# Expert down-projection of the first feed-forward stage rewritten as three split F32R products, with the hidden activations held in PSUM

A Trainium2 kernel in raw Bass, reviewed for correctness before it was run.

## The reference

~~~python
import numpy as np
import jax
import jax.numpy as jnp
def _softmax(x, axis=-1):
    return jax.nn.softmax(x, axis=axis)
def _gelu(x):
    return jax.nn.gelu(x, approximate=True)
def _silu(x):
    return jax.nn.silu(x)
def _sigmoid(x):
    return jax.nn.sigmoid(x)
def _layernorm(x, axis=-1, eps=1e-05):
    m = jnp.mean(x, axis=axis, keepdims=True)
    v = jnp.var(x, axis=axis, keepdims=True)
    return (x - m) / jnp.sqrt(v + eps)
def _scatter_add(tgt, idx, src, axis=0):
    return tgt.at[idx].add(src)
def _segment_sum(src, seg, n):
    return jax.ops.segment_sum(src, seg, n)
kernel_name = 'mk_metaformer_d2_conv_nhwc512_r4_d45907'
def setup_inputs(seed: int=0):
    np.random.seed(seed)
    _w = jnp.asarray
    def _rec_inputs():
        import jax
        import jax.numpy as jnp
        _gk = jax.random.key(seed)
        x = -9.26e-05 + 0.9999 * jax.random.normal(jax.random.fold_in(_gk, 1), (8, 24, 24, 128), jnp.float32)
        return x
    x = _rec_inputs()
    def _L0_conv_setup():
        import jax, jax.numpy as jnp
        import numpy as np
        DIM = 128
        HID = 16
        MAX_LEN = 24
        key = jax.random.key(seed)
        ks = jax.random.split(key, 10)
        B, S = (8, 24)
        x = jax.random.normal(ks[0], (B, S, S, DIM), dtype=jnp.float32)
        s_in = 1.0 / np.sqrt(DIM)
        s_hid = 1.0 / np.sqrt(HID)
        return {'x': x, 'wq_w': jax.random.normal(ks[1], (HID, DIM), jnp.float32) * s_in, 'wq_b': jax.random.normal(ks[2], (HID,), jnp.float32) * 0.01, 'wk_w': jax.random.normal(ks[3], (HID, DIM), jnp.float32) * s_in, 'wk_b': jax.random.normal(ks[4], (HID,), jnp.float32) * 0.01, 'wv_w': jax.random.normal(ks[5], (HID, DIM), jnp.float32) * s_in, 'wv_b': jax.random.normal(ks[6], (HID,), jnp.float32) * 0.01, 'out_w': jax.random.normal(ks[7], (DIM, HID), jnp.float32) * s_hid, 'out_b': jax.random.normal(ks[8], (DIM,), jnp.float32) * 0.01, 'w_bias_table': jax.random.normal(ks[9], (MAX_LEN, MAX_LEN), jnp.float32) * 0.1}
    _L0_conv_all = _L0_conv_setup()
    _L0_conv_in = {k: v for k, v in _L0_conv_all.items() if k in ('wq_w', 'wq_b', 'wk_w', 'wk_b', 'wv_w', 'wv_b', 'out_w', 'out_b', 'w_bias_table')}
    del _L0_conv_all
    def _L0_ffn_setup():
        import jax, jax.numpy as jnp
        import numpy as np
        B, T, D = (4, 256, 128)
        E, TOP_K, H = (8, 2, 64)
        key = jax.random.key(seed)
        ks = jax.random.split(key, 8)
        s = 0.02
        return {'x': jax.random.normal(ks[0], (B, T, D), dtype=jnp.float32), 'router': jax.random.normal(ks[1], (D, E), dtype=jnp.float32) * s, 'shared_gate': jax.random.normal(ks[2], (D, H), dtype=jnp.float32) * s, 'shared_up': jax.random.normal(ks[3], (D, H), dtype=jnp.float32) * s, 'shared_down': jax.random.normal(ks[4], (H, D), dtype=jnp.float32) * s, 'W_gate': jax.random.normal(ks[5], (E, D, H), dtype=jnp.float32) * s, 'W_up': jax.random.normal(ks[6], (E, D, H), dtype=jnp.float32) * s, 'W_down': jax.random.normal(ks[7], (E, H, D), dtype=jnp.float32) * s}
    _L0_ffn_all = _L0_ffn_setup()
    _L0_ffn_in = {k: v for k, v in _L0_ffn_all.items() if k in ('router', 'shared_gate', 'shared_up', 'shared_down', 'W_gate', 'W_up', 'W_down')}
    del _L0_ffn_all
    def _L1_conv_setup():
        import jax, jax.numpy as jnp
        import numpy as np
        key = jax.random.key(seed)
        k1, k2, k3, k4, k5 = jax.random.split(key, 5)
        B, H, W, C = (4, 16, 16, 128)
        ratio = 8
        d = C // ratio
        x = jax.random.normal(k1, (B, H, W, C), dtype=jnp.float32)
        Wq = jax.random.normal(k2, (C, d), dtype=jnp.float32) * np.sqrt(2.0 / C)
        Wk = jax.random.normal(k3, (C, d), dtype=jnp.float32) * np.sqrt(2.0 / C)
        Wv = jax.random.normal(k4, (C, C), dtype=jnp.float32) * np.sqrt(2.0 / C)
        gamma = jax.random.normal(k5, (1,), dtype=jnp.float32)
        return {'x': x, 'Wq': Wq, 'Wk': Wk, 'Wv': Wv, 'gamma': gamma}
    _L1_conv_all = _L1_conv_setup()
    _L1_conv_in = {k: v for k, v in _L1_conv_all.items() if k in ('Wq', 'Wk', 'Wv', 'gamma')}
    del _L1_conv_all
    def _L1_ffn_setup():
        import jax, jax.numpy as jnp
        import numpy as np
        CAPACITY_FACTOR = 1.2
        key = jax.random.key(seed)
        k1, k2, k3 = jax.random.split(key, 3)
        B, S, D, E = (8, 1024, 128, 16)
        x = jax.random.normal(k1, (B, S, D), dtype=jnp.float32)
        switch_w = jax.random.normal(k2, (E, D), dtype=jnp.float32) * 0.02
        switch_b = jnp.zeros((E,), dtype=jnp.float32)
        expert_w = jax.random.normal(k3, (E, D, D), dtype=jnp.float32) * 0.02
        expert_b = jnp.zeros((E, D), dtype=jnp.float32)
        return {'x': x, 'switch_w': switch_w, 'switch_b': switch_b, 'expert_w': expert_w, 'expert_b': expert_b}
    _L1_ffn_all = _L1_ffn_setup()
    _L1_ffn_in = {k: v for k, v in _L1_ffn_all.items() if k in ('switch_w', 'switch_b', 'expert_w', 'expert_b')}
    del _L1_ffn_all
    return {'x': x, 'L0_conv_wq_w': _L0_conv_in['wq_w'], 'L0_conv_wq_b': _L0_conv_in['wq_b'], 'L0_conv_wk_w': _L0_conv_in['wk_w'], 'L0_conv_wk_b': _L0_conv_in['wk_b'], 'L0_conv_wv_w': _L0_conv_in['wv_w'], 'L0_conv_wv_b': _L0_conv_in['wv_b'], 'L0_conv_out_w': _L0_conv_in['out_w'], 'L0_conv_out_b': _L0_conv_in['out_b'], 'L0_conv_w_bias_table': _L0_conv_in['w_bias_table'], 'L0_ffn_router': _L0_ffn_in['router'], 'L0_ffn_shared_gate': _L0_ffn_in['shared_gate'], 'L0_ffn_shared_up': _L0_ffn_in['shared_up'], 'L0_ffn_shared_down': _L0_ffn_in['shared_down'], 'L0_ffn_W_gate': _L0_ffn_in['W_gate'], 'L0_ffn_W_up': _L0_ffn_in['W_up'], 'L0_ffn_W_down': _L0_ffn_in['W_down'], 'L1_conv_Wq': _L1_conv_in['Wq'], 'L1_conv_Wk': _L1_conv_in['Wk'], 'L1_conv_Wv': _L1_conv_in['Wv'], 'L1_conv_gamma': _L1_conv_in['gamma'], 'L1_ffn_switch_w': _L1_ffn_in['switch_w'], 'L1_ffn_switch_b': _L1_ffn_in['switch_b'], 'L1_ffn_expert_w': _L1_ffn_in['expert_w'], 'L1_ffn_expert_b': _L1_ffn_in['expert_b']}
def reference(x, L0_conv_wq_w, L0_conv_wq_b, L0_conv_wk_w, L0_conv_wk_b, L0_conv_wv_w, L0_conv_wv_b, L0_conv_out_w, L0_conv_out_b, L0_conv_w_bias_table, L0_ffn_router, L0_ffn_shared_gate, L0_ffn_shared_up, L0_ffn_shared_down, L0_ffn_W_gate, L0_ffn_W_up, L0_ffn_W_down, L1_conv_Wq, L1_conv_Wk, L1_conv_Wv, L1_conv_gamma, L1_ffn_switch_w, L1_ffn_switch_b, L1_ffn_expert_w, L1_ffn_expert_b):
    import jax
    import jax.numpy as jnp
    def _L0_conv_ref(x, wq_w, wq_b, wk_w, wk_b, wv_w, wv_b, out_w, out_b, w_bias_table):
        import jax, jax.numpy as jnp
        import numpy as np
        DIM = 128
        HID = 16
        MAX_LEN = 24
        B, H, W, C = x.shape
        q = jnp.einsum('bhwc,dc->bhwd', x, wq_w) + wq_b
        k = jnp.einsum('bhwc,dc->bhwd', x, wk_w) + wk_b
        v = jnp.einsum('bhwc,dc->bhwd', x, wv_w) + wv_b
        w_bias = w_bias_table[:H, :W]
        max_k = jnp.max(k, axis=0, keepdims=True)
        exp_k = jnp.exp(k - max_k)
        exp_w_bias = jnp.exp(w_bias)
        num = jnp.einsum('iw,bhwd->bhid', exp_w_bias, exp_k * v)
        den = jnp.einsum('iw,bhwd->bhid', exp_w_bias, exp_k)
        y = jax.nn.sigmoid(q) * num / den
        return jnp.einsum('bhwd,cd->bhwc', y, out_w) + out_b
    def _L0_ffn_ref(x, router, shared_gate, shared_up, shared_down, W_gate, W_up, W_down):
        import jax, jax.numpy as jnp
        import numpy as np
        B, T, D = (4, 256, 128)
        E, TOP_K, H = (8, 2, 64)
        b, t, d = x.shape
        n = b * t
        x_flat = x.reshape(n, d)
        shared_out = jax.nn.silu(x_flat @ shared_gate) * (x_flat @ shared_up) @ shared_down
        probs = jax.nn.softmax(x_flat @ router, axis=-1)
        topk_scores, topk_idx = jax.lax.top_k(probs, TOP_K)
        combine = jnp.zeros((n, E), dtype=x.dtype)
        combine = combine.at[jnp.arange(n)[:, None], topk_idx].set(topk_scores)
        gate = jax.nn.silu(jnp.einsum('nd,edh->enh', x_flat, W_gate))
        up = jnp.einsum('nd,edh->enh', x_flat, W_up)
        y = jnp.einsum('enh,ehd->end', gate * up, W_down)
        routed_out = jnp.einsum('ne,end->nd', combine, y)
        return (shared_out + routed_out).reshape(b, t, d)
    def _L1_conv_ref(x, Wq, Wk, Wv, gamma):
        import jax, jax.numpy as jnp
        import numpy as np
        B, H, W, C = x.shape
        N = H * W
        q = jnp.einsum('bhwc,cd->bhwd', x, Wq).reshape(B, N, -1)
        k = jnp.einsum('bhwc,cd->bhwd', x, Wk).reshape(B, N, -1)
        v = jnp.einsum('bhwc,cd->bhwd', x, Wv).reshape(B, N, C)
        energy = jnp.einsum('bid,bjd->bij', k, q)
        attn = jax.nn.softmax(energy, axis=-1)
        out = jnp.einsum('bij,bjc->bic', attn, v)
        out = out.reshape(B, H, W, C)
        return gamma * out
    def _L1_ffn_ref(x, switch_w, switch_b, expert_w, expert_b):
        import jax, jax.numpy as jnp
        import numpy as np
        CAPACITY_FACTOR = 1.2
        B, S, D = x.shape
        E = switch_w.shape[0]
        N = B * S
        xf = x.reshape(N, D)
        logits = xf @ switch_w.T + switch_b
        probs = jax.nn.softmax(logits, axis=-1)
        route_probs = jnp.max(probs, axis=-1)
        routes = jnp.argmax(probs, axis=-1)
        oh = jax.nn.one_hot(routes, E, dtype=jnp.int32)
        pos = jnp.take_along_axis(jnp.cumsum(oh, axis=0), routes[:, None], axis=1)[:, 0] - 1
        capacity = int(CAPACITY_FACTOR * N / E)
        keep = pos < capacity
        buf = jnp.zeros((E, capacity, D), dtype=xf.dtype).at[routes, pos].set(xf)
        y = jnp.einsum('ecd,efd->ecf', buf, expert_w) + expert_b[:, None, :]
        gathered = y[routes, jnp.minimum(pos, capacity - 1)]
        out = jnp.where(keep[:, None], gathered, xf) * route_probs[:, None]
        return out.reshape(B, S, D)
    def _gn(v, G=32, eps=1e-05):
        B_, H_, W_, C_ = v.shape
        g = v.reshape(B_, H_, W_, G, C_ // G)
        m = jnp.mean(g, axis=(1, 2, 4), keepdims=True)
        s = jnp.var(g, axis=(1, 2, 4), keepdims=True)
        return ((g - m) / jnp.sqrt(s + eps)).reshape(v.shape)
    def _ln_c(v, eps=1e-06):
        m = jnp.mean(v, axis=-1, keepdims=True)
        s = jnp.var(v, axis=-1, keepdims=True)
        return (v - m) / jnp.sqrt(s + eps)
    def _ln_t(v, eps=1e-05):
        m = jnp.mean(v, axis=-1, keepdims=True)
        s = jnp.var(v, axis=-1, keepdims=True)
        return (v - m) / jnp.sqrt(s + eps)
    def _to_tokens(v):
        B_, H_, W_, C_ = v.shape
        return v.reshape(B_, H_ * W_, C_)
    def _from_tokens(t, like):
        return t.reshape(like.shape)
    x = x + _L0_conv_ref(_ln_c(x), L0_conv_wq_w, L0_conv_wq_b, L0_conv_wk_w, L0_conv_wk_b, L0_conv_wv_w, L0_conv_wv_b, L0_conv_out_w, L0_conv_out_b, L0_conv_w_bias_table)
    t = _to_tokens(x)
    t = t + _L0_ffn_ref(_ln_t(t), L0_ffn_router, L0_ffn_shared_gate, L0_ffn_shared_up, L0_ffn_shared_down, L0_ffn_W_gate, L0_ffn_W_up, L0_ffn_W_down)
    x = _from_tokens(t, x)
    x = x + _L1_conv_ref(_ln_c(x), L1_conv_Wq, L1_conv_Wk, L1_conv_Wv, L1_conv_gamma)
    t = _to_tokens(x)
    t = t + _L1_ffn_ref(_ln_t(t), L1_ffn_switch_w, L1_ffn_switch_b, L1_ffn_expert_w, L1_ffn_expert_b)
    x = _from_tokens(t, x)
    return x
_drawn_inputs = setup_inputs
def setup_inputs(seed=0):
    import zlib
    import numpy as np
    out = dict(_drawn_inputs(seed))
    spreads = {'L1_ffn_switch_b': (0.0, 0.27), 'L1_ffn_expert_b': (0.0, 2.0)}
    factors = {'L0_conv_wq_b': 8.0,
     'L0_conv_wk_b': 64.0,
     'L0_conv_wv_b': 4.797,
     'L0_ffn_router': 8.0,
     'L0_ffn_shared_gate': 4.161,
     'L0_ffn_shared_up': 4.079,
     'L0_ffn_shared_down': 4.108,
     'L0_ffn_W_gate': 8.0,
     'L0_ffn_W_up': 8.0,
     'L0_ffn_W_down': 8.0,
     'L1_ffn_expert_w': 4.413}
    for name, (base, spread) in spreads.items():
        noise = np.random.default_rng([zlib.crc32(name.encode()), seed]).standard_normal(out[name].shape)
        drawn = base * np.exp(spread * noise) if base else spread * noise
        out[name] = jnp.asarray(drawn.astype(out[name].dtype))
    for name, factor in factors.items():
        out[name] = (out[name] * factor).astype(out[name].dtype)
    return out
~~~

## The kernel before

This version passed the check below.

Parts that the change does not touch are left out, as marked.

~~~python
from contextlib import ExitStack
import concourse.bass as bass
from concourse import mybir
F32 = mybir.dt.float32
F32R = mybir.dt.float32r
BF16 = mybir.dt.bfloat16
I32 = mybir.dt.int32
ALU = mybir.AluOpType
ACT = mybir.ActivationFunctionType
AX = mybir.AxisListType
B, S, C = 8, 24, 128
SS = S * S
N = B * SS
P = 128
NT = N // P
HID = 16
G96 = 4 * S
T96 = SS // G96
E2, H2 = 8, 64
NB2 = E2 // 2 + 1
E1 = 16
CAP = int(1.2 * N / E1)
SR = P
SLOTS = E1 * 3 * SR
GT = 9
CH = 3 * P
HALF = SS // 2
NB_SS = -(-SS // P)
EPS_C, EPS_T = 1e-6, 1e-5
K_ID, K_TRI, K_ONE, K_DIAG, K_SEL, K_SGN, K_PRI, K_EB = 0, 128, 256, 384, 480, 992, 994, 1026
K_N = K_EB + 16
K_COLS = K_N + NT
class Steps:
    def __init__(self, eng, sem):
        self.eng, self.sem, self.base, self.n = eng, sem, 0, 0
    def did(self, ins):
        ins.then_inc(self.sem, 1)
        self.n += 1
    def wait(self):
        self.eng.wait_ge(self.sem, self.base + self.n)
    def enter(self, i, per):
        self.start, self.per = self.base + self.n, per
# ... lines 43 to 46 left out
def metaformer_kernel(nc, A, out):
    ctx = ExitStack()
    with ctx:
        def sb(name, shape, dt=F32):
            return ctx.enter_context(nc.sbuf_tensor(name, shape, dt))
        early, early_sems = ExitStack(), []
        def sem(name):
            early_sems.append(early.enter_context(nc.semaphore(name)))
# ... lines 55 to 57 left out
        def late_sem(name):
            return ctx.enter_context(nc.semaphore(name))
        def late_sems(name, n=2):
            return [late_sem(f"{name}{j}") for j in range(n)]
        R = sb("R", [P, NT, C])
# ... lines 63 to 65 left out
        NG = NT // GT
# ... lines 67 to 75 left out
        psum = [ctx.enter_context(nc.psum_tensor(f"ps{j}", [P, 1024], F32)) for j in range(4)]
        bank = [psum[j // 2][:, (j % 2) * 512:(j % 2) * 512 + 512] for j in range(8)]
        slots = nc.dram_tensor("slots", [2 * SLOTS + N, C], F32, kind="Internal").ap()
        combine_w = nc.dram_tensor("combine_w", [E2, N], F32, kind="Internal").ap()
        def norm_stats(d, src, n, p, rows, eps, var_ok, mean=0.5):
            for t in range(n):
                ins = nc.vector.bn_stats(st[p][:rows, t, :], src[:, t, :])
            norm_moments(d, ins, n, p, rows, eps, var_ok, mean)
        def norm_moments(d, ins, n, p, rows, eps, var_ok, mean=0.5):
            moments(d, ins, st[p][:rows, 0:n, :], sm[p], n, rows, eps, var_ok, mean)
        def moments(d, ins, s, m, n, rows, eps, var_ok, mean):
            d.did(ins)
            d.wait()
            d.did(nc.vector.tensor_tensor(m[:rows, 1, :n], s[:, :, 1], s[:, :, 4], ALU.subtract))
            d.did(nc.vector.tensor_tensor(m[:rows, 0, :n], s[:, :, 1], s[:, :, 4], ALU.add))
            d.did(nc.vector.tensor_tensor(m[:rows, 2, :n], s[:, :, 2], s[:, :, 5], ALU.add))
            d.wait()
            d.did(nc.vector.tensor_tensor(m[:rows, 3, :n], m[:rows, 1, :n], m[:rows, 1, :n], ALU.mult))
            d.did(nc.vector.tensor_scalar(m[:rows, 4, :n], m[:rows, 0, :n], mean, None, ALU.mult))
            d.wait()
            d.did(nc.vector.scalar_tensor_tensor(m[:rows, 3, :n], m[:rows, 3, :n], C / 4.0, m[:rows, 2, :n],
                                                 ALU.mult, ALU.add))
            d.wait()
            nc.vector.tensor_scalar(m[:rows, 5, :n], m[:rows, 3, :n], 1.0 / C, eps,
                                    ALU.mult, ALU.add).then_inc(var_ok, 1)
        NORM_STEPS = 7
        def norm_rstd(n, p, rows, rstd_ok):
            nc.gpsimd.tensor_tensor(rstd[p][:rows, :n], sm[p][:rows, 5, :n], neg_half[:rows, :n],
                                    ALU.pow).then_inc(rstd_ok, 1)
        def norm_apply(src, n, p, rows, xn_ok):
            for t in range(n):
                ins = nc.vector.tensor_scalar(xn[p][:rows, t, :], src[:, t, :], sm[p][:rows, 4, t:t + 1],
                                              rstd[p][:rows, t:t + 1], ALU.subtract, ALU.mult)
            ins.then_inc(xn_ok, 1)
        wkvq = sb("wkvq", [C, 3 * HID])
        bkvq = sb("bkvq", [G96, T96 * 3 * HID])
        wo = sb("wo", [33, C])
        tabT = sb("tabT", [G96, S])
        Wmix = sb("Wmix", [G96, G96])
        wcol = 2 * NB2 * P - P
        wstage = sb("wstage", [C, wcol + 2 * C])
        gu_w = [sb(f"gu_w{h}", [C, wcol + 2 * C], F32R) for h in range(2)]
        wd = sb("wd", [P, NB2, C])
        rt2 = sb("rt2", [C, E2])
        rt1 = sb("rt1", [C, E1])
        rb1 = sb("rb1", [P, E1])
        gam = sb("gam", [P, 1])
        ew = sb("ew", [C, E1, C])
        eb = sb("eb", [P, E1, C])
        ebr = sb("ebr", [E1, C])
        W_QK, W_V = wcol, wcol + C
        ld = sem("ld")
        ld2 = sem("ld2")
        local = ExitStack()
        ctx.callback(local.close)
        def lsb(name, shape, dt=F32):
            return local.enter_context(nc.sbuf_tensor(name, shape, dt))
        kvq = lsb("kvq", [G96, B, T96, 3 * HID])
        stage1 = ExitStack()
        ctx.callback(stage1.close)
        xall = stage1.enter_context(nc.sbuf_tensor("xall", [G96, B * T96, C], F32))
        NB1 = B * T96
        st1 = stage1.enter_context(nc.sbuf_tensor("st1", [G96, NB1, 6], F32))
        sm1 = stage1.enter_context(nc.sbuf_tensor("sm1", [G96, 4, NB1], F32))
        rstd1 = stage1.enter_context(nc.sbuf_tensor("rstd1", [G96, NB1], F32))
        half1 = stage1.enter_context(nc.sbuf_tensor("half1", [G96, 2 * T96], F32))
        scaled = [stage1.enter_context(nc.sbuf_tensor(f"scaled{j}", [G96, T96 * 3 * HID], F32)) for j in range(2)]
        centre = stage1.enter_context(nc.sbuf_tensor("centre", [P, P], F32))
        wc = stage1.enter_context(nc.sbuf_tensor("wc", [C, 3 * HID], F32))
        xaT = [wide0[:, p * SS:(p + 1) * SS] for p in range(2)]
        KB = (4, 5, 6)
        xa_in = sems("xa_in", B)
        xaT_ps, xaT_ok, var_ok, rstd_ok, kvq_ps, scl_ok, kvq_ok, wc_ps, wc_ok, cen = (
            sem(n) for n in "xaT_ps xaT_ok var_ok rstd_ok kvq_ps scl_ok kvq_ok wc_ps wc_ok cen".split())
        dve1, msk = sem("dve1"), sem("msk")
        wo0 = sem("wo0")
# ... lines 152 to 154 left out
        with nc.Block() as block:
            @block.sync
            def _(sp):
                for b in range(B):
                    sp.dma_start(xall[:, T96 * b:T96 * (b + 1), :],
                                 A["x"][b].rearrange("(t r) w c -> (r w) t c", r=4)).then_inc(xa_in[b], 16)
                    if b == 0:
                        sp.dma_start(ident, A["konst"][:, K_ID:K_ID + P]).then_inc(ldi, 16)
                        sp.dma_start(wkvq[:], A["wkvq"]).then_inc(ldw, 16)
                    if b == 2:
                        sp.dma_start(bkvq[:], A["bkvq"].to_broadcast([G96, T96 * 3 * HID])).then_inc(ldb, 16)
                for k in range(4):
                    sp.dma_start(tabT[k * S:(k + 1) * S, :], A["tabT"]).then_inc(ldt, 16)
                sp.dma_start(konst[:, K_ID + P:], A["konst"][:, K_ID + P:]).then_inc(ldk, 16)
                sp.wait_ge(wo0, 1)
                sp.dma_start(wo[0:HID, :], A["woT"]).then_inc(ldo, 16)
# ... lines 171 to 272 left out
            def _(act):
                def copy1(b):
# ... lines 275 to 277 left out
                    nc.scalar.activation(xaT[b % 2].rearrange("c (h n) -> c h n", h=2),
                                         psum[b % 2][:].rearrange("c (h n) -> c h n", h=2)[:, :, :HALF],
                                         ACT.Copy).then_inc(xaT_ok, 1)
                copy1(0)
                act.wait_ge(wc_ps, 1)
                nc.scalar.activation(wc[:], bank[7][:, :3 * HID], ACT.Copy).then_inc(wc_ok, 1)
                for b in range(1, B):
                    copy1(b)
        stage1.close()
        TD = T96 * HID
# ... lines 288 to 297 left out
        TOK = (6, 7, 0, 1)
# ... lines 299 to 308 left out
        with nc.Block() as block:
            @block.vector
            def _(dve):
# ... lines 312 to 321 left out
                for h in range(2):
                    nc.vector.tensor_tensor(half(ek, h), kv4[:, 4 * h:4 * h + 4, :, 0, :],
                                            kx[:].unsqueeze(1).to_broadcast([G96, 4, T96, HID]),
                                            ALU.subtract).then_inc(ksub, 1)
                dve.wait_ge(eqs, 1)
                d.did(nc.vector.tensor_scalar(eq[:], eq[:], 1.0, None, ALU.add))
# ... lines 328 to 358 left out
            def _(act):
# ... lines 360 to 365 left out
                for h in range(2):
                    act.wait_ge(mix_ps, h + 1)
                    nc.scalar.activation(mt[:, 2 * h], bank[3 * h + 2][:TD, :CH], ACT.Copy).then_inc(qTs, 1)
                act.wait_ge(ones2, 1)
                for h in range(2):
# ... lines 371 to 376 left out
                    if h == 0:
                        act.wait_ge(lds, 16)
                        nc.scalar.activation(gu_w[0][:], wstage[:], ACT.Copy).then_inc(split_h, 1)
                for g in range(2):
                    act.wait_ge(nm3, g + 1)
# ... lines 382 to 396 left out
            def _(sp):
                sp.dma_start(wd[:, 0:NB2 - 1, :], A["wd"].rearrange("(k p) c -> p k c", p=P)).then_inc(ld2, 16)
                sp.dma_start(wd[0:H2, NB2 - 1, :], A["wd_s"]).then_inc(ld2, 16)
                sp.dma_start(rt2[:], A["rt2"]).then_inc(ld2, 16)
                sp.wait_ge(ones2, 1)
# ... lines 402 to 441 left out
        BEFORE = 2
        var5, rs5, xn5, dve5, k0 = (late_sem(n) for n in "var5 rs5 xn5 dve5 k0".split())
        V = [sb(f"V{p}", [P, NB_SS, C + 1]) for p in range(2)]
        Q = [sb(f"Q{p}", [97, NB_SS * P], F32R) for p in range(3)]
        K = [sb(f"K{p}", [97, NB_SS * P], F32R) for p in range(3)]
        carry = sb("carry", [P, 2, E1])
        lg2 = sb("lg2", [P, NT, E2])
        mx = [sb(f"mx{p}", [P, NB_SS - 1 + P]) for p in range(2)]
        pt_tiles = [wide0[:, p * NB_SS * NB_SS * P:(p + 1) * NB_SS * NB_SS * P].rearrange("j (k i) -> j k i", k=NB_SS)
                    for p in range(2)]
        nomax = sb("nomax", [33, SS])
        local = ExitStack()
        ctx.callback(local.close)
        xTH, xTL = wide1, wide2
        lm3, lg3 = sems("lm3"), sems("lg3")
        tr3, xt3, xl3 = (sem(n) for n in "tr3 xt3 xl3".split())
        dve3b, ex3, spl3, cps3, cH3, sl3, wz3 = (
            sem(n) for n in "dve3b ex3 spl3 cps3 cH3 sl3 wz3".split())
        cs, cin = sems("cs"), sems("cin")
        cT = lsb("cT", [E2, N])
        CB = [0, 1, 4, 5, 6, 7]
        TB = 4
        TH = NT // 2
        EARLY = TH // TB
        d8, ex8 = ([a[:, h * TH:(h + 1) * TH] for h in range(2)] for a in (
            lsb("d8", [P, NT, E2]), lsb("ex8", [P, NT, E2])))
        weights = lsb("weights", [P, NT, E2])
        w8 = [lsb(f"w8_{k}", [P, TH, E2]) for k in range(3)]
        col = [lsb(f"col{k}", [P, TH]) for k in range(2)]
        TOP2_STEPS = 15
        def wide(c):
            return c[:].unsqueeze(2).to_broadcast([P, TH, E2])
        def first_max(d, v, oh, tmp, m):
            pri = konst[:, K_PRI:K_PRI + E2].unsqueeze(1).to_broadcast([P, TH, E2])
            d.did(nc.vector.tensor_tensor(tmp[:], v, wide(m), ALU.is_equal))
            d.wait()
            d.did(nc.vector.tensor_tensor(tmp[:], tmp[:], pri, ALU.mult))
            d.wait()
            d.did(nc.vector.tensor_reduce(m[:], tmp[:], AX.X, ALU.max))
            d.wait()
            d.did(nc.vector.tensor_tensor(oh[:], tmp[:], wide(m), ALU.is_equal))
            d.wait()
        def choose(d, h):
            lg = lg2[:, h * TH:(h + 1) * TH, :]
            d.did(nc.vector.tensor_reduce(col[0][:], lg, AX.X, ALU.max))
            d.wait()
            nc.vector.tensor_tensor(d8[h], lg, wide(col[0]), ALU.subtract).then_inc(sl3, 1)
            first_max(d, lg, w8[0], w8[2], col[0])
            d.eng.wait_ge(sl3, h + 1)
            d.did(nc.vector.scalar_tensor_tensor(lg, w8[0][:], -1.0e30, d8[h], ALU.mult, ALU.add))
            d.wait()
# ... lines 493 to 496 left out
        def weigh(d, h):
            d.eng.wait_ge(ex3, h + 1)
            d.did(nc.vector.tensor_reduce(col[0][:], ex8[h], AX.X, ALU.add))
            d.wait()
# ... lines 501 to 503 left out
            nc.vector.tensor_tensor(weights[:, h * TH:(h + 1) * TH], w8[1][:], wide(col[1]),
                                    ALU.mult).then_inc(spl3, 1)
        cB = [pt_tiles[0][:, 0:E2 // 2, 0:CH], pt_tiles[1][:, 0:E2 // 2, P:P + CH]]
        def spread(sp, c):
            at = slice(CH * c, CH * (c + 1))
            by_half = combine_w[:, at].rearrange("(k two) n -> two k n", two=2)
            for half in range(2):
                sp.dma_start(cB[c % 2][H2 * half:H2 * (half + 1)],
                             by_half[half:half + 1].to_broadcast([H2, E2 // 2, CH])).then_inc(cin[c % 2], 16)
        with nc.Block() as block:
            @block.gpsimd
            def _(pool):
                nc.gpsimd.memset(wd[H2:P, NB2 - 1, :], 0.0).then_inc(wz3, 1)
            @block.vector
            def _(dve):
# ... lines 519 to 526 left out
                def low_halves3(g):
                    for u in range(3 * g, 3 * g + 3):
                        dve.wait_ge(xt3, u + 1)
                        at = slice(CH * u, CH * (u + 1))
                        nc.vector.tensor_tensor(xTL[:, at], bank[CB[u % 6]][:, :CH], xTH[:, at].bitcast(F32),
                                                ALU.subtract).then_inc(xl3, 1)
                def keep_logits(g):
                    u = 3 * g + 2
# ... lines 535 to 553 left out
            def _(act):
                for i in range(TRIPS3):
                    for u in range(6):
# ... lines 557 to 561 left out
                        nc.scalar.activation(xTH[:, slice(CH * (6 * i + u), CH * (6 * i + u + 1))], bank[CB[u]][:, :CH],
                                             ACT.Copy).then_inc(xt3, 1)
                act.wait_ge(sl3, 1)
                nc.scalar.activation(ex8[0], d8[0], ACT.Exp).then_inc(ex3, 1)
            @block.tensor
            def _(pe):
# ... lines 568 to 589 left out
        with nc.Block() as block:
            @block.vector
            def _(dve):
                d = Steps(dve, dve3b)
                d.n = TOP2_STEPS
                choose(d, 1)
                weigh(d, 1)
            @block.sync
            def _(sp):
                for j, (first, end) in enumerate(((0, EARLY), (EARLY, NT // TB))):
                    at = slice(first * TB * P, end * TB * P)
                    sp.wait_ge(cH3, end)
                    sp.dma_start(combine_w[:, at], cT[:, at]).then_inc(cs[j], 16)
                    if j == 0:
                        sp.wait_ge(cs[0], 16)
                        for c in range(2):
                            spread(sp, c)
                sp.wait_ge(cs[1], 16)
            @block.scalar
            def _(act):
                def high_weights(first, end):
                    for b in range(first, end):
                        act.wait_ge(cps3, b + 1)
                        nc.scalar.activation(cT[:, b * TB * P:(b + 1) * TB * P], bank[b % 8][:E2, :],
                                             ACT.Copy).then_inc(cH3, 1)
                high_weights(0, EARLY)
                act.wait_ge(sl3, 2)
                nc.scalar.activation(ex8[1], d8[1], ACT.Exp).then_inc(ex3, 1)
                high_weights(EARLY, NT // TB)
            @block.tensor
            def _(pe):
                for b in range(NT // TB):
                    if b == EARLY:
                        pe.wait_ge(spl3, 2)
                    if b >= 8:
                        pe.wait_ge(cH3, b - 7)
                    for t in range(TB):
                        last = nc.tensor.transpose(bank[b % 8][:E2, t * P:(t + 1) * P], weights[:, b * TB + t, :], ident)
                    last.then_inc(cps3, 1)
        s4 = [wstage[:, q * CH:(q + 1) * CH] for q in range(2)]
        t4 = [lsb(f"t4_{q}", [P, CH]) for q in range(2)]
        h4 = [lsb(f"h4_{q}", [P, CH]) for q in range(3)]
        y4 = [xTf[p][:] for p in range(2)]
        g_ps, u_ps, s_ok, t_ok, h_ok, dn, yS, zt, R_ok = (
            sem(n) for n in "g_ps u_ps s_ok t_ok h_ok dn yS zt R_ok".split())
        zrow = lsb("zrow", [P, 12, C])
        z4, zf4 = sem("z4"), sem("zf4")
        ZFILLS = SLOTS // (SR * 12) + NT // 12
        CHUNKS = N // CH
        UNITS = CHUNKS * NB2
        LAG = 3
        def shared(u):
            return u % NB2 == NB2 - 1
        def pair(u):
            return (NB2 - 1) * (u // NB2) + u % NB2
        def pair_unit(v):
            return v // (NB2 - 1) * NB2 + v % (NB2 - 1)
        def rows(u):
            return H2 if shared(u) else P
        with nc.Block() as block:
            @block.gpsimd
            def _(pool):
                z = Steps(pool, k0)
                firsts = [(K[q][:], 0.0) for q in range(3)] + [(Q[q][64:97, :], 0.0) for q in range(3)]
                firsts += [(Q[q][r:r + 1, :], -1.0) for q in range(3) for r in (64, 96)]
                firsts += [(Q[q][:, SS:], 0.0) for q in range(3)]
                firsts += [(V[p][64:P, NB_SS - 1, :C], 0.0) for p in range(2)]
                firsts += [(V[p][:, :, C:C + 1], 1.0) for p in range(2)] + [(carry[:], 0.0)]
                firsts += [(mx[p][:], 0.0) for p in range(2)] + [(nomax[:], 0.0)]
                firsts += [(pt_tiles[p][64:P, NB_SS - 1, :], 0.0) for p in range(2)]
                firsts += [(pt_tiles[0][:, :, SS:], 0.0), (pt_tiles[1][:, :, :P - SS % P], 0.0)]
                for u in range(UNITS):
                    if shared(u):
                        continue
                    v, c = pair(u), u // NB2
                    pool.wait_ge(cin[c % 2], 32 * (c // 2 + 1))
                    pool.wait_ge(s_ok, u + 1)
                    if v >= 2:
                        pool.wait_ge(h_ok, pair_unit(v - 2) + 1)
                    nc.gpsimd.tensor_tensor(t4[v % 2][:], cB[c % 2][:, u % NB2, :], s4[u % 2], ALU.mult).then_inc(t_ok, 1)
                    if v == 8:
                        nc.gpsimd.memset(zrow[:], 0.0).then_inc(z4, 1)
                    elif v > 8 and v - 9 < len(firsts):
                        ap, value = firsts[v - 9]
                        pool.wait_ge(t_ok, v + 1)
                        z.did(nc.gpsimd.memset(ap.bitcast(F32), value))
                        z.wait()
                assert len(firsts) <= 39
                z.wait()
                for g in range(BEFORE):
                    pool.wait_ge(var5, g + 1)
                    norm_rstd(GT, g, P, rs5)
            @block.sync
            def _(sp):
                for c in range(2, 4):
                    sp.wait_ge(t_ok, (NB2 - 1) * (c - 1))
                    spread(sp, c)
                sp.wait_ge(z4, 1)
                for c in range(4, CHUNKS):
                    sp.wait_ge(t_ok, (NB2 - 1) * (c - 1))
                    spread(sp, c)
                    for k in range(4 * (c - 4), min(4 * (c - 3), SLOTS // (SR * 12))):
                        sp.dma_start(slots[k * SR * 12:(k + 1) * SR * 12, :].rearrange("(p t) c -> p t c", t=12),
                                     zrow[:SR]).then_inc(zf4, 16)
                    if c - 8 in range(NT // 12):
                        first = SLOTS + (c - 8) * P * 12
                        sp.dma_start(slots[first:first + P * 12, :].rearrange("(p t) c -> p t c", t=12),
                                     zrow[:]).then_inc(zf4, 16)
                sp.wait_ge(zf4, 16 * ZFILLS)
            @block.tensor
            def _(pe):
                def product3(o, w, at):
                    nc.tensor.matmul(o, gu_w[0][:, w], xTH[:, at], start=True, stop=False)
                    nc.tensor.matmul(o, gu_w[0][:, w], xTL[:, at], start=False, stop=False)
                    return nc.tensor.matmul(o, gu_w[1][:, w], xTH[:, at], start=False, stop=True)
                def feed(u):
                    c, k = divmod(u, NB2)
                    tokens = slice(CH * c, CH * (c + 1))
                    if u >= 2:
                        pe.wait_ge(s_ok, u - 1)
                        if shared(u - 2):
                            pe.wait_ge(h_ok, u - 1)
                    product3(bank[u % 2][:, :CH], slice(2 * k * P, (2 * k + 1) * P), tokens).then_inc(g_ps, 1)
                    if not shared(u):
                        v = pair(u)
                        if v >= 3:
                            pe.wait_ge(h_ok, pair_unit(v - 3) + 1)
                        product3(bank[2 + v % 3][:, :CH], slice((2 * k + 1) * P, (2 * k + 2) * P), tokens).then_inc(u_ps, 1)
                def down(u):
                    c, k = divmod(u, NB2)
                    o, q = bank[5 + c % 2][:, :CH], u % 3
                    if k == 0 and c >= 2:
                        pe.wait_ge(yS, c - 1)
                    pe.wait_ge(h_ok, u + 1)
                    nc.tensor.matmul(o, wd[:, k, :], h4[q][:], start=k == 0, stop=k == NB2 - 1).then_inc(dn, 1)
                def back(c):
                    pe.wait_ge(yS, c + 1)
                    if c:
                        pe.wait_ge(R_ok, c)
                    for t in range(3):
                        last = nc.tensor.transpose(bank[7][:, t * P:(t + 1) * P], y4[c % 2][:, t * P:(t + 1) * P], ident)
                    last.then_inc(zt, 1)
                pe.wait_ge(wz3, 1)
                for u in range(UNITS + LAG):
                    if u < UNITS:
                        feed(u)
                    if u >= LAG:
                        down(u - LAG)
                    c, k = divmod(u - LAG - 1, NB2)
                    if k == 0 and c >= 1:
                        back(c - 1)
                back(CHUNKS - 1)
            @block.scalar
            def _(act):
                def silu(u):
                    act.wait_ge(g_ps, u + 1)
                    if u >= 2:
                        if shared(u - 2):
                            act.wait_ge(h_ok, u - 1)
                        else:
                            act.wait_ge(t_ok, pair(u - 2) + 1)
                    r = rows(u)
                    nc.scalar.activation(s4[u % 2][:r], bank[u % 2][:r, :CH], ACT.Silu).then_inc(s_ok, 1)
                def channels(c):
                    act.wait_ge(dn, NB2 * (c + 1))
                    if c >= 2:
                        act.wait_ge(zt, c - 1)
                    nc.scalar.activation(y4[c % 2], bank[5 + c % 2][:, :CH], ACT.Copy).then_inc(yS, 1)
                silu(0)
                for u in range(UNITS + LAG + 1):
                    if u + 1 < UNITS:
                        silu(u + 1)
                    c, k = divmod(u - LAG + 1, NB2)
                    if k == 0 and c >= 1:
                        channels(c - 1)
            @block.vector
            def _(dve):
                def hidden(u):
                    if u >= 3:
                        dve.wait_ge(dn, u - 2)
                    if shared(u):
                        dve.wait_ge(s_ok, u + 1)
                        nc.vector.tensor_tensor(h4[u % 3][:H2], bank[u % 2][H2:P, :CH], s4[u % 2][:H2], ALU.mult).then_inc(h_ok, 1)
                    else:
                        dve.wait_ge(u_ps, pair(u) + 1)
                        dve.wait_ge(t_ok, pair(u) + 1)
                        nc.vector.tensor_tensor(h4[u % 3][:], bank[2 + pair(u) % 3][:, :CH], t4[pair(u) % 2][:],
                                                ALU.mult).then_inc(h_ok, 1)
                def residual(c):
                    dve.wait_ge(zt, c + 1)
                    at = slice(3 * c, 3 * c + 3)
                    nc.vector.tensor_tensor(R[:, at, :], R[:, at, :], bank[7][:, :CH].rearrange("p (t c) -> p t c", c=C),
                                            ALU.add).then_inc(R_ok, 1)
                def ahead(u):
                    if u < 6:
                        g = u // 3
                        for t in range(3 * (u % 3), 3 * (u % 3) + 3):
                            ins = nc.vector.bn_stats(st[g][:, t, :], R[:, GT * g + t, :])
                        if u % 3 == 2:
                            norm_moments(f, ins, GT, g, P, EPS_C, var5)
                    elif u < 9:
                        if u == 6:
                            dve.wait_ge(rs5, 1)
                        for t in range(3 * (u - 6), 3 * (u - 6) + 3):
                            ins = nc.vector.tensor_scalar(xn[0][:, t, :], R[:, t, :], sm[0][:, 4, t:t + 1],
                                                          rstd[0][:, t:t + 1], ALU.subtract, ALU.mult)
                        if u == 8:
                            ins.then_inc(xn5, 1)
                f = Steps(dve, dve5)
                for u in range(UNITS + LAG + 2):
                    if u < UNITS:
                        hidden(u)
                    c, k = divmod(u - LAG - 2, NB2)
                    if k == 0 and c >= 1:
                        residual(c - 1)
                    if UNITS - 2 * NB2 <= u < UNITS:
                        if u == UNITS - 2 * NB2:
                            dve.wait_ge(R_ok, CHUNKS // 2)
                        ahead(u - UNITS + 2 * NB2)
                residual(CHUNKS - 1)
        local.close()
        GN = GT * P
        JB = [(k * P, min(P, SS - k * P)) for k in range(NB_SS)]
        PT = pt_tiles
        PT_AT = [0, P - SS % P]
        hT, lT = wide1, wide2
        SPLIT = 5
        gidx = sb("gidx", [P, NT], I32)
# ... lines 818 to 842 left out
        NBANK = 4
        TR_AT, YE_AT = (2, 3), (4, 5)
        ROUTED = NG - 1
        DENSE0 = GT * ROUTED
        GROUP = ((0, 9), (9, 18), (18, 31), (31, 36))
        FIRST2 = GROUP[2][0]
        TAIL = ((18, 21), (21, 24), (24, 27), (27, 31), (31, 34), (34, 36))
        TAIL_AT = (2, 3, 2, 3, 2, 3)
        SETS = ((27, 28), (29, 30), (31, 32), (33, 34, 35))
        STEPS = [(k, q) for k in range(len(SETS)) for q in range(4)]
# ... lines 853 to 864 left out
        NXE, NYE = 9, 6
# ... lines 866 to 888 left out
        out_t = out.rearrange("b h w c -> (b h w) c").rearrange("(t p) c -> p t c", p=P)
        def halves(ap, rows=P):
            return ap[:rows].rearrange("r (h n) -> r h n", h=2)[:, :, :HALF]
        def i_blocks(n):
# ... lines 893 to 925 left out
        with nc.Block() as block:
# ... lines 927 to 1009 left out
            def _(dve):
# ... lines 1011 to 1024 left out
                def stack(n):
# ... lines 1026 to 1028 left out
                    nc.vector.scalar_tensor_tensor(
                        sQK[n % 2][:].rearrange("r (h n) -> r h n", h=2), halves(psum[2]), konst[:, K_SGN + 1:K_SGN + 2],
                        sH[n % 2][:].bitcast(F32).rearrange("r (h n) -> r h n", h=2),
                        ALU.mult, ALU.subtract).then_inc(st_ok, 1)
                def low_row(n):
                    dve.wait_ge(mH, n + 1)
                    nc.vector.tensor_tensor(K[n % 3][96:97, :SS], psum[1][0:1, :SS], K[n % 3][64:65, :SS].bitcast(F32),
                                            ALU.subtract).then_inc(mL, 1)
                def attended(n, ks):
                    blocks = i_blocks(n)
# ... lines 1039 to 1051 left out
                def low_halves(n):
                    g, chunks = ahead(n)
                    for c in chunks:
                        dve.wait_ge(t_hi, 3 * g + c + 1)
                        at = slice(g * GN + c * CH, g * GN + (c + 1) * CH)
                        nc.vector.tensor_tensor(lT[:, at], bank[4 + c % 2][:, :CH], hT[:, at].bitcast(F32),
                                                ALU.subtract).then_inc(t_lo, 1)
                def add_bias(g, c):
                    dve.wait_ge(l_ps, 3 * g + c + 1)
# ... lines 1061 to 1068 left out
                def route_max(g):
# ... lines 1070 to 1076 left out
                    nc.vector.tensor_tensor(route("lx", g), route("lg", g), per_expert(c[:, 0], n),
                                            ALU.subtract).then_inc(d6, 1)
                    r.did(nc.vector.tensor_tensor(route("w1", g), route("lg", g), per_expert(c[:, 0], n), ALU.is_equal))
                def route_first(g):
# ... lines 1081 to 1137 left out
                def weigh_dense(g):
# ... lines 1139 to 1150 left out
                    nc.vector.tensor_tensor(drop_w[:, at], prob[:, first:GROUP[g][1]], c[:, 7, k:],
                                            ALU.subtract).then_inc(dw9, 1)
                d.base = BEFORE * NORM_STEPS
                nc.vector.tensor_copy(tri[:], konst[:, K_TRI:K_TRI + P]).then_inc(k6, 1)
                nc.vector.tensor_copy(ones[:], konst[:, K_ONE:K_ONE + P]).then_inc(k6, 1)
                low_halves(-3)
                for n in range(-2, B):
# ... lines 1158 to 1309 left out
            def _(act):
                def high_halves(n):
                    g, chunks = ahead(n)
                    for c in chunks:
                        act.wait_ge(t_ps, 3 * g + c + 1)
                        nc.scalar.activation(hT[:, g * GN + c * CH:g * GN + (c + 1) * CH], bank[4 + c % 2][:, :CH],
                                             ACT.Copy).then_inc(t_hi, 1)
                def router_copy(g, c):
                    act.wait_ge(l_tr, 3 * g + c + 1)
                    if 3 * g + c >= 2:
                        act.wait_ge(l_ps, 3 * g + c - 1)
                    nc.scalar.activation(router_in(g, c)[:], l_bank(g, c)[:, :CH], ACT.Copy).then_inc(l_xt, 1)
                def route_exp(g):
                    act.wait_ge(d6, g + 1)
                    nc.scalar.activation(route("lx", g), route("lx", g), ACT.Exp).then_inc(ex6, 1)
                for n in range(-3, B):
                    g = behind(n, 4)
                    for k in range(NB_SS):
# ... lines 1328 to 1335 left out
                        if k == 0 and 0 <= n + 2 < B:
# ... lines 1337 to 1339 left out
                            nc.scalar.activation(sH[n % 2][:].rearrange("r (h n) -> r h n", h=2), halves(psum[2]),
                                                 ACT.Copy, scale=konst[:, K_SGN:K_SGN + 1]).then_inc(sh_ok, 1)
                        if k == 1 and behind(n, 5) is not None:
                            router_copy(behind(n, 5), 0)
# ... lines 1344 to 1365 left out
                    if 0 <= n + 1 < B:
                        act.wait_ge(mT, n + 2)
                        nc.scalar.activation(K[(n + 1) % 3][64:65, :SS], psum[1][0:1, :SS], ACT.Copy).then_inc(mH, 1)
                    if behind(n, 5) == 0:
                        router_copy(0, 2)
# ... lines 1371 to 1381 left out
                def copy_tail(c):
                    first, end = TAIL[c]
                    act.wait_ge(trT, c + 1)
                    if c == 2:
                        act.wait_ge(lcT, 1)
                    nc.scalar.activation(tail_xT(c), bank[TAIL_AT[c]][:, :(end - first) * P], ACT.Copy).then_inc(cpT, 1)
                route_exp(1)
                act.wait_ge(rs6, 6)
# ... lines 1390 to 1408 left out
                for e in range(E1):
                    q = e % NBANK
                    act.wait_ge(tr7, e + 1)
                    if e >= NBANK:
                        act.wait_ge(ym7, e - NBANK + 1)
                    nc.scalar.activation(xeT[q], bank[TR_AT[e % 2]][:, :3 * SR], ACT.Copy).then_inc(xt7, 1)
                    if e >= 2:
                        store(e - 2)
                for e in range(E1 - 2, E1):
                    store(e)
                act.wait_ge(wt9, 1)
                nc.scalar.activation(wT[:, :4 * P], bank[4][:E1, :], ACT.Copy).then_inc(wc9, 1)
                act.wait_ge(wt9, 2)
                nc.scalar.activation(wT[:, 4 * P:8 * P], bank[4][:E1, :], ACT.Copy)
                nc.scalar.activation(wT[:, 8 * P:], bank[5][:E1, :P], ACT.Copy).then_inc(wc9, 1)
            @block.tensor
            def _(pe):
# ... lines 1426 to 1494 left out
                def attend(n, k):
# ... lines 1496 to 1499 left out
                    if k in (0, 3) and n:
                        pe.wait_ge(o_ok, NB_SS * (n - 1) + (3 if k == 0 else NB_SS))
                    for jk in range(NB_SS):
                        last = nc.tensor.matmul(bank[6 + k // 3][:, k % 3 * (C + 1):(k % 3 + 1) * (C + 1)],
# ... lines 1504 to 1699 left out
def lay_out(inputs):
# ... lines 1701 to 1704 left out
    qk = [np.tile(g["L1_conv_Wq"], (1, 4)), np.tile(g["L1_conv_Wk"], (1, 4))]
    return {
# ... lines 1707 to 1709 left out
        "bkvq": np.tile(np.concatenate([g[f"L0_conv_w{n}_b"] for n in "kvq"]), T96)[None],
# ... lines 1711 to 1723 left out
def kernel(**inputs):
# ... lines 1725 to 1729 left out
    A = {n[3:]: nc.dram_tensor(n, a.shape, mybir.dt.from_np(a.dtype), kind="ExternalInput").ap()
         for n, a in arrays.items()}
    out = nc.dram_tensor("out", (B, S, S, C), F32, kind="ExternalOutput").ap()
# ... lines 1733 to 1736 left out
~~~

## The change

The down matmul of the mixture-of-experts stage ran on plain fp32 operands. It now uses the high/low F32R scheme of the gate and up projections: `wd` is split once into `wdH` and `wdL`, each hidden tile is split into `hH` (ScalarE) and `hL` (VectorE), and three products accumulate in one bank. The fp32 hidden value stays in its up-projection bank, or in `hS` for the shared expert, so that little SBUF is added. The Silu table is touched early and the second `spread` moves into the next block, which shortens the preceding one.

~~~diff
--- before.py
+++ after.py
@@ -115,8 +115,9 @@
         wcol = 2 * NB2 * P - P
         wstage = sb("wstage", [C, wcol + 2 * C])
         gu_w = [sb(f"gu_w{h}", [C, wcol + 2 * C], F32R) for h in range(2)]
         wd = sb("wd", [P, NB2, C])
+        wdH, wdL = (sb(n, [P, NB2, C], F32R) for n in ("wdH", "wdL"))
         rt2 = sb("rt2", [C, E2])
         rt1 = sb("rt1", [C, E1])
         rb1 = sb("rb1", [P, E1])
         gam = sb("gam", [P, 1])
@@ -454,10 +455,10 @@
         ctx.callback(local.close)
         xTH, xTL = wide1, wide2
         lm3, lg3 = sems("lm3"), sems("lg3")
         tr3, xt3, xl3 = (sem(n) for n in "tr3 xt3 xl3".split())
-        dve3b, ex3, spl3, cps3, cH3, sl3, wz3 = (
-            sem(n) for n in "dve3b ex3 spl3 cps3 cH3 sl3 wz3".split())
+        dve3b, ex3, spl3, cps3, cH3, wdh, sl3, wz3 = (
+            sem(n) for n in "dve3b ex3 spl3 cps3 cH3 wdh sl3 wz3".split())
         cs, cin = sems("cs"), sems("cin")
         cT = lsb("cT", [E2, N])
         CB = [0, 1, 4, 5, 6, 7]
         TB = 4
@@ -465,8 +466,9 @@
         EARLY = TH // TB
         d8, ex8 = ([a[:, h * TH:(h + 1) * TH] for h in range(2)] for a in (
             lsb("d8", [P, NT, E2]), lsb("ex8", [P, NT, E2])))
         weights = lsb("weights", [P, NT, E2])
+        once = lsb("once", [P, 1])
         w8 = [lsb(f"w8_{k}", [P, TH, E2]) for k in range(3)]
         col = [lsb(f"col{k}", [P, TH]) for k in range(2)]
         TOP2_STEPS = 15
         def wide(c):
@@ -601,11 +603,9 @@
                     sp.wait_ge(cH3, end)
                     sp.dma_start(combine_w[:, at], cT[:, at]).then_inc(cs[j], 16)
                     if j == 0:
                         sp.wait_ge(cs[0], 16)
-                        for c in range(2):
-                            spread(sp, c)
-                sp.wait_ge(cs[1], 16)
+                        spread(sp, 0)
             @block.scalar
             def _(act):
                 def high_weights(first, end):
                     for b in range(first, end):
@@ -614,8 +614,11 @@
                                              ACT.Copy).then_inc(cH3, 1)
                 high_weights(0, EARLY)
                 act.wait_ge(sl3, 2)
                 nc.scalar.activation(ex8[1], d8[1], ACT.Exp).then_inc(ex3, 1)
+                nc.scalar.activation(once[0:1, :], konst[0:1, K_ID:K_ID + 1], ACT.Silu)
+                act.wait_ge(wz3, 1)
+                nc.scalar.activation(wdH[:], wd[:], ACT.Copy).then_inc(wdh, 1)
                 high_weights(EARLY, NT // TB)
             @block.tensor
             def _(pe):
                 for b in range(NT // TB):
@@ -627,12 +630,14 @@
                         last = nc.tensor.transpose(bank[b % 8][:E2, t * P:(t + 1) * P], weights[:, b * TB + t, :], ident)
                     last.then_inc(cps3, 1)
         s4 = [wstage[:, q * CH:(q + 1) * CH] for q in range(2)]
         t4 = [lsb(f"t4_{q}", [P, CH]) for q in range(2)]
-        h4 = [lsb(f"h4_{q}", [P, CH]) for q in range(3)]
+        hH = [lsb(f"hH{q}", [P, CH], F32R) for q in range(3)]
+        hL = [lsb(f"hL{q}", [P, CH], F32R) for q in range(3)]
+        hS = lsb("hS", [H2, CH])
         y4 = [xTf[p][:] for p in range(2)]
-        g_ps, u_ps, s_ok, t_ok, h_ok, dn, yS, zt, R_ok = (
-            sem(n) for n in "g_ps u_ps s_ok t_ok h_ok dn yS zt R_ok".split())
+        g_ps, u_ps, s_ok, t_ok, h_ok, hh_ok, hl_ok, dn, yS, zt, R_ok, wdl = (
+            sem(n) for n in "g_ps u_ps s_ok t_ok h_ok hh_ok hl_ok dn yS zt R_ok wdl".split())
         zrow = lsb("zrow", [P, 12, C])
         z4, zf4 = sem("z4"), sem("zf4")
         ZFILLS = SLOTS // (SR * 12) + NT // 12
         CHUNKS = N // CH
@@ -643,8 +648,10 @@
         def pair(u):
             return (NB2 - 1) * (u // NB2) + u % NB2
         def pair_unit(v):
             return v // (NB2 - 1) * NB2 + v % (NB2 - 1)
+        def held(u):
+            return hS[:] if shared(u) else bank[2 + pair(u) % 3][:, :CH]
         def rows(u):
             return H2 if shared(u) else P
         with nc.Block() as block:
             @block.gpsimd
@@ -680,8 +687,10 @@
                     pool.wait_ge(var5, g + 1)
                     norm_rstd(GT, g, P, rs5)
             @block.sync
             def _(sp):
+                spread(sp, 1)
+                sp.wait_ge(cs[1], 16)
                 for c in range(2, 4):
                     sp.wait_ge(t_ok, (NB2 - 1) * (c - 1))
                     spread(sp, c)
                 sp.wait_ge(z4, 1)
@@ -712,17 +721,22 @@
                     product3(bank[u % 2][:, :CH], slice(2 * k * P, (2 * k + 1) * P), tokens).then_inc(g_ps, 1)
                     if not shared(u):
                         v = pair(u)
                         if v >= 3:
-                            pe.wait_ge(h_ok, pair_unit(v - 3) + 1)
+                            pe.wait_ge(hl_ok, pair_unit(v - 3) + 1)
                         product3(bank[2 + v % 3][:, :CH], slice((2 * k + 1) * P, (2 * k + 2) * P), tokens).then_inc(u_ps, 1)
                 def down(u):
                     c, k = divmod(u, NB2)
                     o, q = bank[5 + c % 2][:, :CH], u % 3
                     if k == 0 and c >= 2:
                         pe.wait_ge(yS, c - 1)
-                    pe.wait_ge(h_ok, u + 1)
-                    nc.tensor.matmul(o, wd[:, k, :], h4[q][:], start=k == 0, stop=k == NB2 - 1).then_inc(dn, 1)
+                    if u == 0:
+                        pe.wait_ge(wdl, 1)
+                    pe.wait_ge(hh_ok, u + 1)
+                    nc.tensor.matmul(o, wdH[:, k, :], hH[q][:], start=k == 0, stop=False)
+                    nc.tensor.matmul(o, wdL[:, k, :], hH[q][:], start=False, stop=False)
+                    pe.wait_ge(hl_ok, u + 1)
+                    nc.tensor.matmul(o, wdH[:, k, :], hL[q][:], start=False, stop=k == NB2 - 1).then_inc(dn, 1)
                 def back(c):
                     pe.wait_ge(yS, c + 1)
                     if c:
                         pe.wait_ge(R_ok, c)
@@ -749,8 +763,13 @@
                         else:
                             act.wait_ge(t_ok, pair(u - 2) + 1)
                     r = rows(u)
                     nc.scalar.activation(s4[u % 2][:r], bank[u % 2][:r, :CH], ACT.Silu).then_inc(s_ok, 1)
+                def high(u):
+                    act.wait_ge(h_ok, u + 1)
+                    if u >= 3:
+                        act.wait_ge(dn, u - 2)
+                    nc.scalar.activation(hH[u % 3][:rows(u)], held(u), ACT.Copy).then_inc(hh_ok, 1)
                 def channels(c):
                     act.wait_ge(dn, NB2 * (c + 1))
                     if c >= 2:
                         act.wait_ge(zt, c - 1)
@@ -758,24 +777,29 @@
                 silu(0)
                 for u in range(UNITS + LAG + 1):
                     if u + 1 < UNITS:
                         silu(u + 1)
+                    if u < UNITS:
+                        high(u)
                     c, k = divmod(u - LAG + 1, NB2)
                     if k == 0 and c >= 1:
                         channels(c - 1)
             @block.vector
             def _(dve):
                 def hidden(u):
-                    if u >= 3:
-                        dve.wait_ge(dn, u - 2)
                     if shared(u):
                         dve.wait_ge(s_ok, u + 1)
-                        nc.vector.tensor_tensor(h4[u % 3][:H2], bank[u % 2][H2:P, :CH], s4[u % 2][:H2], ALU.mult).then_inc(h_ok, 1)
+                        if u >= NB2:
+                            dve.wait_ge(hl_ok, u - NB2 + 1)
+                        nc.vector.tensor_tensor(held(u), bank[u % 2][H2:P, :CH], s4[u % 2][:H2], ALU.mult).then_inc(h_ok, 1)
                     else:
                         dve.wait_ge(u_ps, pair(u) + 1)
                         dve.wait_ge(t_ok, pair(u) + 1)
-                        nc.vector.tensor_tensor(h4[u % 3][:], bank[2 + pair(u) % 3][:, :CH], t4[pair(u) % 2][:],
-                                                ALU.mult).then_inc(h_ok, 1)
+                        nc.vector.tensor_tensor(held(u), held(u), t4[pair(u) % 2][:], ALU.mult).then_inc(h_ok, 1)
+                def low(u):
+                    dve.wait_ge(hh_ok, u + 1)
+                    r = rows(u)
+                    nc.vector.tensor_tensor(hL[u % 3][:r], held(u), hH[u % 3][:r].bitcast(F32), ALU.subtract).then_inc(hl_ok, 1)
                 def residual(c):
                     dve.wait_ge(zt, c + 1)
                     at = slice(3 * c, 3 * c + 3)
                     nc.vector.tensor_tensor(R[:, at, :], R[:, at, :], bank[7][:, :CH].rearrange("p (t c) -> p t c", c=C),
@@ -795,11 +819,15 @@
                                                           rstd[0][:, t:t + 1], ALU.subtract, ALU.mult)
                         if u == 8:
                             ins.then_inc(xn5, 1)
                 f = Steps(dve, dve5)
+                dve.wait_ge(wdh, 1)
+                nc.vector.tensor_tensor(wdL[:], wd[:], wdH[:].bitcast(F32), ALU.subtract).then_inc(wdl, 1)
                 for u in range(UNITS + LAG + 2):
                     if u < UNITS:
                         hidden(u)
+                    if 1 <= u <= UNITS:
+                        low(u - 1)
                     c, k = divmod(u - LAG - 2, NB2)
                     if k == 0 and c >= 1:
                         residual(c - 1)
                     if UNITS - 2 * NB2 <= u < UNITS:
~~~

## The check

The check is the build for the chip, then a run in the instruction-level simulator with its race detector on. The run must end, and the outputs must be finite and agree with the reference within bounds. The ways it can end:

A. it passes
B. a data race: two accesses to the same memory (SBUF, PSUM or DRAM) that nothing orders, a PSUM bank conflict among them
C. a semaphore race: a wait that different increments can meet, or an increment or clear that is not ordered with a wait and can change what the wait sees
D. deadlock or hang: instructions wait on each other for ever, whether the build finds the cycle, the simulator stops, or the run times out
E. NaN or inf turns up in an output or on the way
F. wrong values: finite, but they differ from the reference by more than the check allows
G. a read of memory that was never written or still holds another tile's data, or an access out of bounds
H. the build refuses the kernel: no space, an operand or instruction that the hardware rules do not allow, or a check of the builder such as low-precision accumulation
I. the chip stops the program with an error

## The review, before the run

Constants: NB2 = 5, CHUNKS = 12, UNITS = 60, 48 pair units, LAG = 3.

**Up banks 2 to 4.** These now have four accesses per pair unit.
- PE writes, and `hidden` multiplies in place after `u_ps` and `t_ok`.
- `high` reads after `act.wait_ge(h_ok, u + 1)`, and `low` reads after `dve.wait_ge(hh_ok, u + 1)`.
- PE reuses the bank after `pe.wait_ge(hl_ok, pair_unit(v - 3) + 1)`, which is the last reader. No two engines can meet in a bank.
- The in-place multiply has one PSUM input and an fp32 output, which the Trainium skill's page "PSUM — Partial Sum Buffer" allows. The next `start=True` resets the written bits.

**`hH` and `hL`, three slots each.** `high(u)` waits `dn >= u-2`, so `down(u-3)` has finished. `down(u-3)` itself waited `hl_ok >= u-2`, so `low(u-3)` has also finished reading `hH`. `low(u)` follows `high(u)`, so `hL` has the same protection. Dropping the `dn` wait from `hidden` is sound because `hidden` no longer writes a ring that `down` reads.

**`hS`, one slot.** Shared units are 5 apart. `dve.wait_ge(hl_ok, u - NB2 + 1)` means `low(u-5)` is done, and `low` had waited for `high(u-5)`.

**Shared unit, upper rows.** Only 64 rows are written, but `down` reads 128. The first shared unit is 4, in slot 1, which unit 1 filled completely. The stale rows are finite and meet zero weights, since `wdH` and `wdL` both derive from the zeroed `wd[H2:P, NB2 - 1, :]`.

**Weights.**
- ACT waits `wz3` before copying. Nothing in this block or the next waits on the `wd` load, and the old PE read depended on that load too. Its `ld2` wait must therefore lie in an earlier block, before the barrier.
- `wdh` orders ACT before DVE. `wdl` orders DVE before PE and carries `wdH` with it.

**Deadlock.**
- PE iteration u needs `high(u-3)` and `low(u-3)`. ACT issues `high(u-3)` before `silu(u-1)`. DVE issues `low(u-3)` right after `hidden(u-2)`.
- `feed(u)` never needs a `low` later than u-3.
- The tight spot is DVE at u = 56, which waits `rs5` until the pool finishes unit 58. That needs `silu(58)`, hence `feed(58)`, whose largest `hl_ok` demand is 56. `low(55)` precedes `ahead(6)` in the same DVE iteration, so the chain closes.
- `high(56)` needs `dn >= 54`, and `down(53)` runs at PE iteration 56.
- Tail: `low(59)` at u = 60, `channels(11)` at u = 62, then the last `back` and `residual`.

**Counts.** `h_ok`, `hh_ok`, `hl_ok` and `dn` each reach 60, each from one engine. Every final value is waited for.

**The moved DMAs.** `spread(sp, 1)` reads columns 384 to 767. The first `combine_w` store covers 0 to 2047, and SP already waited `cs[0]`. The second store covers 2048 onward and is disjoint. `cs[1]` is waited before c = 2, and the first chunk to need it is c = 5. `cin[1]` still gains 32 per spread.

**Accumulation.** `start` is set only on the first product at k = 0. `stop` is set only on the last product at k = 4. Banks 5 and 6 are reused after `yS`.

**Quadrants and dtypes.** Each DVE op with two SBUF inputs starts both at partition 0. F32R writes and `.bitcast(F32)` subtractions repeat the existing pattern.

**Numerics.** Only the low-by-low term is dropped, as in `product3`. A flip of the later argmax is unlikely.

**Least trusted: SBUF space.**
- `wdH` and `wdL` add 5120 B per partition for the rest of the kernel. `hH`, `hL` and `hS` replace 4608 B with 10752 B.
- Summing the visible tensors and inferring the hidden ones gives about 200,300 B before and 211,600 B after at this stage. The Trainium skill's page "SBUF — State Buffer" gives about 208 KiB usable, which is 212,992 B.
- It fits by roughly 1.3 KB on that estimate. The later stage's allocations are partly out of view and also lose 5 KB.

**`once`.** It is written and never read, and later ACT increments order it.

Chances: A 80%, B 3%, C 1%, D 2%, E 1%, F 3%, G 1%, H 8%, I 1%.

Forecast: A

## The result

The version passed the check. It also gave the right result on a Trainium2 chip.

## Why

The version built, passed the simulator with its race detector on, and gave the right result on a Trainium2 chip. No variant with a part left out was run, so each slip below is worked out from the code and marked "not run".

**Up banks 2 to 4.** The hidden value now stays in its bank after the multiply. ScalarE reads it in `high`, then VectorE reads it in `low`. The order is `u_ps`, `h_ok`, `hh_ok`, `hl_ok`, and PE returns only after `pe.wait_ge(hl_ok, pair_unit(v - 3) + 1)`.

The small slip would have been to keep the old `h_ok` there. With NB2 = 5, the bank's former unit is u-4 for k = 0, 1, 2. In those trips `down(u - 4)`, issued one PE trip earlier, has already waited for that unit's `hl_ok`.

For k = 3 the former unit is u-3, and `down(u - 3)` comes after `feed(u)` in the same trip. Only units 3, 8, ..., 58 depend on the new wait. There PE could have written a bank that ScalarE or VectorE was still reading (not run).

**The `hH` and `hL` rings.** The `dn` wait moved from `hidden` to `high`: `act.wait_ge(dn, u - 2)`. It says that the last product of unit u-3 is done, and that product had waited for `low(u-3)`. `low(u)` comes after `high(u)` through `hh_ok`, so one wait protects both rings. Had it been dropped from `hidden` and not put into `high`, the copy into `hH[u % 3]` could have met PE's read of the same slot at u = 59, where no `silu(u+1)` stands before `high(u)` (not run).

**`hS`.** It has one slot, written every fifth unit. `dve.wait_ge(hl_ok, u - NB2 + 1)` puts the write after `low(u-5)`, which had waited for `high(u-5)`.

**Progress.** In PE's trip u, `feed(u)` comes before `down(u - 3)`. In VectorE's trip, `hidden(u)` comes before `low(u-1)`. `down(u-3)` therefore needs a low half that VectorE issues right after `hidden(u-2)`, and that needs no feed later than `feed(u-2)`. The one exception is `low(56)`, which stands behind VectorE's `rs5` wait at u = 56 and so needs `feed(58)`; PE issues that before `down(56)`.

With LAG = 0 this would break. `down(u)` would stand before `feed(u+1)` on PE, and `low(u)` after `hidden(u+1)` on VectorE. PE would wait for `high(u)`, ScalarE's `silu(u+1)` and VectorE's `hidden(u+1)` for `feed(u+1)`, and none could move (not run).

**Padding rows.** A shared unit fills 64 rows of its slot while `down` contracts over 128. Unit u-3, which last filled the slot, is always a pair unit, so the stale rows are finite. They meet zeros in `wdH` and `wdL`, because ScalarE waits `wz3` before copying `wd`.

**Weights and the moved transfers.** `wdh` orders ScalarE's copy before VectorE's subtraction, and `wdl` orders that before the first `down`. `spread(sp, 1)` reads columns 384 to 767, and the first store, waited through `cs[0]`, covers 0 to 2047. The second store starts at 2048, inside chunk 5, and `sp.wait_ge(cs[1], 16)` stands before chunk 2's spread. `cT`, which that store reads, lives until `local.close()` after the block.

**Numerics.** `held(u)` is fp32 in both forms, so `low` subtracts the rounded copy from the full value. Of the four partial products, the three issued leave out the low-by-low one. Had the hidden value been stored as F32R first, the low half would have carried nothing (not run).

**Not settled.** The build shows that the tensors fit, but not the margin. The size of the numerical error and any gain in time are not shown either.

## On a chip

The version gave the right result on a Trainium2 chip, so that question is answered for the run made. A simulator pass alone would have left open whether F32R rounding and the overlap of three engines in the PSUM banks behave alike on silicon; the Trainium skill's page "PSUM — Partial Sum Buffer" says that two engines in one bank and quadrant at once raise an error and are not arbitrated. For the rounding, no page shown says whether the simulator and the chip agree.

## The review in hindsight

The forecast was right. Two steps decided it: following each up bank to its new last reader (`hl_ok`, not `h_ok`), and showing that the `dn` wait now in `high` covers both rings. The progress argument at u = 56 was also worked through with numbers and holds.

One place was closed too lightly. Of `once` the review says only that "It is written and never read, and later ACT increments order it". The instruction also reads `konst[0:1, K_ID:K_ID + 1]`, and that source was not checked, although memory never written holds NaN in the simulator. The code shown suggests the answer, though the definition of `ident` is left out: the load into `konst` starts at `K_ID + P`, while a separate load fills `ident` from columns `K_ID` to `K_ID + P`. That fits `ident` being a view of the first columns of `konst`.

SBUF space was named as least trusted, with an estimate of about 1.3 KB to spare. The build accepted the kernel, which confirms the direction but not the figure.

## What to carry to other kernels

When a value is left in its PSUM bank to save a copy, find the bank's new last reader and move the reuse wait to that reader's semaphore; check that this reader is ordered after every other reader, and wait for each one that it is not. Then work out which trips really depend on the wait, since a lagging consumer may cover most of them and hide a wrong one. When a ring's writer moves to another engine, its reuse wait must move with it, unless the new writer is already ordered after the ring's reader, as `low(u)` is here through `hh_ok`. For each pair of engines, compare the lag of the consumer with the order in which the producers issue their work.
